# A change to a kernel

A Trainium2 kernel in raw Bass. Each change is traced through the code before it is run; then its result is given, and at the end why.

## The inputs

From the reference program:

~~~python
kernel_name = 'mk_prb_d1_jaxref_r8_723c67'
~~~

The reference program's inputs, by name, type and shape:

~~~text
L0_attn_x: float32 [8, 512, 128]
L0_attn_ln_g: float32 [128]
L0_attn_ln_b: float32 [128]
L0_attn_w_qkv: float32 [128, 384]
L0_attn_b_qkv: float32 [384]
L0_attn_w_rel: float32 [8, 16]
L0_attn_w_out: float32 [128, 128]
L0_attn_b_out: float32 [128]
L0_ffn_W_r: float32 [128, 128]
L0_ffn_W_k: float32 [128, 128]
L0_ffn_W_v: float32 [128, 128]
L0_ffn_mu_r: float32 [128]
L0_ffn_mu_k: float32 [128]
~~~

## The kernel

This version passes the check below. Parts that the changes do not touch are left out, as marked.

~~~python
from contextlib import ExitStack
import numpy as np
import concourse.bass as bass
from concourse import mybir
B, T, C, H, HD = 8, 512, 128, 16, 8
P = 128
TB = T // P
G = H // 4
STEPS = G * TB
LEAD = 6
HALF = 64
H2 = H // 2
Q_PARTS = (0, 1, 0)
K_PARTS = (0, 0, 1)
NPROD = len(Q_PARTS)
KREL = NPROD * HD
KMAX = 2 * KREL
KROWS = KMAX + 2
SCORE_HEADS = (0, 2, 1, 3)
MAX_HEADS = (1, 3, 0, 2)
VW = 32
WARM_UP = 10
AV_AFTER = {"first": 2, "middle": 1, "last": 2}
RING = 16
EARLY = 4
EPS = 1e-5
SCALE = HD ** -0.5
W_Q, W_K, W_V, W_R, W_KF, W_VF, W_O = range(7)
C_G, C_B, C_BQ, C_BK, C_MUR, C_MUK = range(6)
PLAN = {
# ... lines 31 to 47 left out
def plan(kind, unit, place):
    use = PLAN.get(unit, [None] * 3)[place]
    return None if use is None or use[1] in {"first": ("prev", "end"), "middle": ("end",), "last": ("next",)}[kind] else use
def ring(early):
    banks = [0, 1, 2]
    for tile in range(3, 4 * STEPS):
        banks.append(banks[-2] if tile in early else 3 - banks[-1] - banks[-2])
    return tuple(banks)
MAX_BANKS = ring((6, 38))
SCORE_BANKS = ring((46, 54))
def since(banks, tile):
    back = 1
    while banks[(tile - back) % (4 * STEPS)] != banks[tile]:
        back += 1
    return back
DRAIN = 4 * (STEPS - LEAD)
DRAIN_BANKS = tuple(n for t in (3, 2, 1) for n in (SCORE_BANKS[DRAIN - t], 3 + MAX_BANKS[4 * STEPS - t]))
def drain_bank(tile):
    return DRAIN_BANKS[(tile - DRAIN) % len(DRAIN_BANKS)]
def rows_of(head, count):
    first = HALF * (head % 2)
    return slice(first, first + count)
def build(nc, x, weights, cols, rows, rel_in, k_rel, ident, out, scratch, rel_scratch, o_scratch, inv_scratch):
    fp32, fp32r, i32 = mybir.dt.float32, mybir.dt.float32r, mybir.dt.int32
    ALU, ACT, AX = mybir.AluOpType, mybir.ActivationFunctionType, mybir.AxisListType
    ctx = ExitStack()
    with ctx:
        def sb(name, shape, dt=fp32):
            return ctx.enter_context(nc.sbuf_tensor(name, shape, dt))
        def sem(name):
            return ctx.enter_context(nc.semaphore(name))
        w_sb = sb("w_sb", [P, 7, C])
# ... lines 80 to 86 left out
        x_all = sb("x_all", [P, B, TB, C])
        stats = sb("stats", [P, B, TB, 6])
        moments = sb("moments", [P, B * TB, 2])
        lnw = sb("lnw", [P, 2, B * TB])
        lny = sb("lny", [P, 2, B * TB])
        lnt = sb("lnt", [P, 2, B * TB])
# ... lines 93 to 98 left out
        rel_parts = sb("rel_parts", [P, 2, T], fp32r)
        full = [sb(f"full_{n}", [P, T]) for n in "qk"]
        parts = [sb(f"parts_{n}", [P, 2, T], fp32r) for n in "qk"]
        Q = sb("Q", [P, H2, T], fp32r)
        K = sb("K", [P, H2, T], fp32r)
        maxima = sb("maxima", [P, 2, 2, 2, 2, 8], fp32r)
        nm_rows = sb("nm_rows", [32, 2, P], fp32r)
        v_stage = sb("v_stage", [P, TB, C])
        V = sb("V", [P, TB, H, VW])
# ... lines 108 to 110 left out
        sums = sb("sums", [P, T // HD])
# ... lines 112 to 130 left out
        max_ps = ctx.enter_context(nc.psum_tensor("max_ps", [P, 3, T], fp32))
        sc_ps = ctx.enter_context(nc.psum_tensor("sc_ps", [P, 3, T], fp32))
        av_ps = ctx.enter_context(nc.psum_tensor("av_ps", [P, T], fp32))
        sh_ps = ctx.enter_context(nc.psum_tensor("sh_ps", [P, T], fp32))
# ... lines 135 to 137 left out
        def score_ps(tile, b):
            if isinstance(b, int) and b == B - 1 and tile >= DRAIN:
                n = drain_bank(tile)
                return sc_ps[:, n, :] if n < 3 else max_ps[:, n - 3, :]
            return sc_ps[:, SCORE_BANKS[tile], :]
        def product_of(n, b):
            return sc_ps[:, 0, :] if n == 1 and isinstance(b, int) and b == 0 else sh_ps[:, :]
        x_first_loaded = sem("x_first_loaded")
        x_early_loaded = sem("x_early_loaded")
        x_late_loaded = sem("x_late_loaded")
        cols_loaded = sem("cols_loaded")
        qk_weights_loaded = sem("qk_weights_loaded")
        weights_loaded = sem("weights_loaded")
        rel_loaded = sem("rel_loaded")
        rows_loaded = sem("rows_loaded")
        ident_loaded = sem("ident_loaded")
        kr_loaded = sem("kr_loaded")
        krel_loaded = [sem(f"krel{n}_loaded") for n in range(2)]
        rel_written = sem("rel_written")
        qrel_loaded = [sem(f"qrel{n}_loaded") for n in range(2)]
        scratch_written = [sem(f"scratch_{n}_written") for n in "qk"]
        slab_loaded = [sem(f"slab{g}_loaded") for g in range(G)]
        m_loaded = [sem(f"m{g}_loaded") for g in range(G)]
# ... lines 161 to 181 left out
        later_stats = sem("later_stats")
        newton_chain = sem("newton_chain")
# ... lines 184 to 188 left out
        full_ready = [sem(f"full_{n}_ready") for n in "qk"]
        high_ready = [sem(f"high_{n}_ready") for n in "qk"]
        parts_ready = [sem(f"parts_{n}_ready") for n in "qk"]
# ... lines 192 to 232 left out
        def bodies(eng, body):
            body("first", 0)
            with eng.Fori(1, B - 1) as b:
                body("middle", b)
            body("last", B - 1)
        def chain(eng, sem_, base):
            done = [base]
            def link(ins):
                ins.then_inc(sem_, 1)
                done[0] = done[0] + 1
                eng.wait_ge(sem_, done[0])
            return link
        def positive(v):
            return not isinstance(v, int) or v > 0
        def slab_loads(b):
            return 64 * (b + 1)
        def by_head(tensor):
            return tensor.rearrange("(p h r) t -> p r h t", p=2, r=KREL)
        def load_rows(eng, operand, base, tensor, heads, signal):
            for p in range(2):
                first = HALF * p + base
                eng.dma_start(operand[first:first + KREL, heads, :].bitcast(fp32),
                              by_head(tensor)[p, :, heads]).then_inc(signal, 16)
        def write_part(eng, tensor, src, of, part, signal):
            slots = [a for a, which in enumerate(of) if which == part]
            step = slots[1] - slots[0] if len(slots) > 1 else 1
            rows_of_part = tensor.rearrange("(c a) t -> c a t", a=NPROD)[:, slots[0]:slots[-1] + 1:step, :]
            eng.dma_start(rows_of_part, src[:, part:part + 1, :].bitcast(fp32).to_broadcast([P, len(slots), T])).then_inc(signal, 16)
        def settle(eng):
            eng.sem_inc(waited, 1)
        @block.sync
        def _(sp):
# ... lines 265 to 267 left out
            def load_slab(g):
                for n, operand in enumerate((Q, K)):
                    load_rows(sp, operand, 0, scratch[n], slice(2 * g, 2 * g + 2), slab_loaded[g])
            def load_m(g, b):
                after = (b - 1) * 4 * STEPS + 16 * (g + 1)
                if positive(after):
                    sp.wait_ge(score_tile, after)
                    settle(sp)
                sp.wait_ge(m_rows_ready, 4 * b + g + 1)
                settle(sp)
                for p in range(2):
                    first = HALF * p + KMAX
                    sp.dma_start(Q[first:first + 2, 2 * g:2 * g + 2, :].bitcast(fp32),
                                 nm_rows[16 * p:16 * (p + 1), g % 2, :].bitcast(fp32)).then_inc(m_loaded[g], 16)
            def slab(g, b):
                after = (b - 1) * 4 * STEPS + 16 * (g + 1)
                if positive(after):
                    sp.wait_ge(score_tile, after)
                    settle(sp)
                load_slab(g)
            raw = o_scratch.rearrange("(h w) t -> h w t", w=VW)
            def write_o(g, b):
                sp.wait_ge(o_raw_ready, 4 * b + g + 1)
                settle(sp)
                if g == 0 and positive(b):
                    sp.wait_ge(o_loaded, 32 * b)
                    settle(sp)
                sp.dma_start(o_scratch[P * g:P * (g + 1)], o_raw[:, :]).then_inc(o_written, 16)
# ... lines 296 to 309 left out
            def load_o(b):
                sp.wait_ge(inv_written, 16 * (b + 1))
                settle(sp)
                if positive(b):
                    sp.wait_ge(oT_ready, b)
                    settle(sp)
                sp.dma_start(oC[:, :], raw[:, 0:HD, :]).then_inc(o_loaded, 16)
                sp.dma_start(invC[:, :], inv_scratch[:, None, :].to_broadcast([H, HD, T])).then_inc(o_loaded, 16)
            def store(b):
                sp.wait_ge(y_ready, b + 1)
                settle(sp)
                sp.dma_start(out[bass.ds(b, 1)].rearrange("o (j p) c -> p (o j) c", p=P), y_sb[:, :, :]).then_inc(y_stored, 16)
            sp.dma_start(x_all[:, 0], x[0].rearrange("(j p) c -> p j c", p=P)).then_inc(x_first_loaded, 16)
            sp.dma_start(rel_sb[:, :], rel_in).then_inc(rel_loaded, 16)
            sp.dma_start(idf[:, :], ident).then_inc(ident_loaded, 16)
            sp.dma_start(kr_sb[:, :], k_rel).then_inc(kr_loaded, 16)
            sp.dma_start(w_sb[:, 0:W_V, :], weights[:, 0:W_V, :]).then_inc(qk_weights_loaded, 16)
            sp.dma_start(x_all[:, 1:EARLY], x[1:EARLY].rearrange("b (j p) c -> p b j c", p=P)).then_inc(x_early_loaded, 16)
            sp.dma_start(x_all[:, EARLY:], x[EARLY:].rearrange("b (j p) c -> p b j c", p=P)).then_inc(x_late_loaded, 16)
            def load_krel(hs, signal):
                for p in range(2):
                    first = HALF * p + KREL
                    sp.dma_start(K[first:first + KROWS - KREL, hs, :].bitcast(fp32),
                                 kr_sb[:, None, :].to_broadcast([KROWS - KREL, hs.stop - hs.start, T])).then_inc(signal, 16)
            first, others = slice(0, 2), slice(2, H2)
            sp.wait_ge(kr_loaded, 16)
            load_krel(first, krel_loaded[0])
            sp.wait_ge(rel_high_ready, 1)
            write_part(sp, rel_scratch, rel_parts, Q_PARTS, 0, rel_written)
            sp.wait_ge(rel_parts_ready, 1)
            write_part(sp, rel_scratch, rel_parts, Q_PARTS, 1, rel_written)
            sp.wait_ge(high_ready[0], 1)
            write_part(sp, scratch[0], parts[0], Q_PARTS, 0, scratch_written[0])
            sp.wait_ge(parts_ready[0], 1)
            write_part(sp, scratch[0], parts[0], Q_PARTS, 1, scratch_written[0])
            sp.dma_start(w_sb[:, W_V:, :], weights[:, W_V:, :]).then_inc(weights_loaded, 16)
            sp.wait_ge(rel_written, 32)
            load_rows(sp, Q, KREL, rel_scratch, first, qrel_loaded[0])
            sp.wait_ge(scratch_written[0], 32)
            load_rows(sp, Q, 0, scratch[0], first, slab_loaded[0])
            sp.wait_ge(scratch_written[1], 32)
            load_slab(1)
            load_krel(others, krel_loaded[1])
            load_rows(sp, Q, KREL, rel_scratch, others, qrel_loaded[1])
            load_slab(2)
            load_slab(3)
            load_m(0, 0)
            def body(kind, b):
                if kind != "first":
                    write_o(3, b - 1)
                    load_sums(b - 1)
                if kind == "last":
                    load_m(1, b)
                    write_inv(b - 1)
                    load_o(b - 1)
                    load_m(2, b)
                    load_m(3, b)
                    store(b - 1)
                    return
                for g in range(G):
                    sp.wait_ge(slab_loaded[g], slab_loads(b))
                    settle(sp)
                load_m(1, b)
                sp.wait_ge(parts_ready[0], b + 2)
                settle(sp)
                write_scratch(0)
                if kind != "first":
                    write_inv(b - 1)
                sp.wait_ge(parts_ready[1], b + 2)
                settle(sp)
                write_scratch(1)
                if kind != "first":
                    load_o(b - 1)
                load_m(2, b)
                for n in range(2):
                    sp.wait_ge(scratch_written[n], 32 * (b + 2))
                    settle(sp)
                slab(0, b + 1)
                write_o(0, b)
                slab(1, b + 1)
                write_o(1, b)
                load_m(3, b)
                slab(2, b + 1)
                write_o(2, b)
                if kind != "first":
                    store(b - 1)
                load_m(0, b + 1)
                slab(3, b + 1)
# ... lines 398 to 404 left out
        def _(pe):
# ... lines 406 to 440 left out
            def use(name, b):
                if name == "inv":
                    return
                name, _, half = name.partition(".")
                if half != "b":
                    take_bank(name, b)
                if name == "xnT":
                    transposes(xn_tok[:, :, :].rearrange(flat), xnT_made, xn_ready, 4 * b)
                elif name == "xaT":
                    transposes(xa_tok[:, :, :].rearrange(flat), xaT_made, xa_ready, 4 * b)
                elif name == "q":
                    pe.wait_ge(xaT_ready, b + 1)
                    by_channel(W_Q, xaT, q_made, half)
                elif name == "k":
                    by_channel(W_K, xaT, k_made, half)
                elif name == "v":
                    by_token(xaT, W_V, v_made, half)
                elif name == "r":
                    pe.wait_ge(xr_ready, b + 1)
                    by_token(xrT, W_R, r_made, half)
                elif name == "kf":
                    pe.wait_ge(xk_ready, b + 1)
                    by_channel(W_KF, xkT, kf_made, half)
                elif name == "kv":
                    pe.wait_ge(kact_ready, b + 1)
                    by_token(kact, W_VF, kv_made, half)
                elif name[0] == "m":
                    g = int(name[1])
                    pe.wait_ge(m_split, 4 * b + g + 1)
                    nc.tensor.transpose(sh_m, maxima[:, g % 2, 1].rearrange("p h a c -> p (h a c)").bitcast(fp32),
                                        idf[:, :]).then_inc(m_made, 1)
                elif name == "out":
                    pe.wait_ge(oT_ready, b + 1)
                    by_token(oT, W_O, out_made, half)
                else:
                    pe.wait_ge(o_raw_ready, 4 * b + int(name[1]) + 1)
                    transposes(o_raw, o_made)
            def max_tile_of(tile, b):
                g, i = tile // 16, tile % 16 // 4
                head = 4 * g + MAX_HEADS[tile % 4]
                n = b * 4 * STEPS + tile
                if tile % 16 == 0:
                    pe.wait_ge(slab_loaded[g], slab_loads(b))
                    if isinstance(b, int) and b == 0 and g < 2:
                        pe.wait_ge(krel_loaded[g], 32)
                        pe.wait_ge(qrel_loaded[g], 32)
                free = n - since(MAX_BANKS, tile) + 1
                if positive(free):
                    pe.wait_ge(rows_maxed, free)
                part = rows_of(head, KMAX)
                nc.tensor.matmul(max_ps[:, MAX_BANKS[tile], :], Q[part, head // 2, i * P:(i + 1) * P], K[part, head // 2, :],
                                 start=True, stop=True).then_inc(max_tile, 1)
            def score_tile_of(s, b, i):
                g, kt = s // 4, s % 4
                n = b * 4 * STEPS + 4 * s + i
                if kt == 0 and i == 0:
                    pe.wait_ge(m_loaded[g], 32 * (b + 1))
                tile = 4 * s + i
                if not isinstance(b, int) or b < B - 1 or tile < DRAIN:
                    free = n - since(SCORE_BANKS, tile) + 1
                    if positive(free):
                        pe.wait_ge(probs_ready, free)
                elif tile >= DRAIN + len(DRAIN_BANKS):
                    pe.wait_ge(probs_ready, n - len(DRAIN_BANKS) + 1)
                elif drain_bank(tile) < 3:
                    last = max(t for t in range(DRAIN) if SCORE_BANKS[t] == drain_bank(tile))
                    pe.wait_ge(probs_ready, b * 4 * STEPS + last + 1)
                else:
                    last = max(t for t in range(4 * STEPS) if MAX_BANKS[t] == drain_bank(tile) - 3)
                    pe.wait_ge(rows_maxed, b * 4 * STEPS + last + 1)
                head = 4 * g + SCORE_HEADS[i]
                part = rows_of(head, KROWS)
                nc.tensor.matmul(score_ps(tile, b), K[part, head // 2, kt * P:(kt + 1) * P], Q[part, head // 2, :],
                                 start=True, stop=True).then_inc(score_tile, 1)
            def av(s, b):
                g, kt = s // 4, s % 4
                pe.wait_ge(probs_ready, b * 4 * STEPS + 4 * s + 4)
                if kt == 0:
                    pe.wait_ge(v_ready, 4 * b + g + 1)
# ... lines 520 to 522 left out
                    last = nc.tensor.matmul(av_ps[VW * hg:VW * (hg + 1), :], V[:, kt, 4 * g + hg, :],
                                            probs[:, (4 * s + i) % RING, :], start=kt == 0, stop=kt == TB - 1)
                last.then_inc(av_step, 1)
            def keep_warm(count):
                for _ in range(count):
                    nc.tensor.transpose(av_ps[:, 0:P], idf[:, :], idf[:, :])
            pe.wait_ge(rel_loaded, 16)
            nc.tensor.matmul(sc_ps[:, 1, :], rel_sb[:, 0:P], rel_sb[:, P:], start=True, stop=True).then_inc(rel_made, 1)
            pe.wait_ge(ident_loaded, 16)
            keep_warm(WARM_UP)
# ... lines 533 to 535 left out
            use("q", 0)
            nc.tensor.matmul(sc_ps[:, 0, :], w_sb[:, W_K, :], xaT[:, :], start=True, stop=True).then_inc(k_made, 1)
            use("xnT", 0)
            keep_warm(40)
            pe.wait_ge(parts_ready[1], 1)
            pe.wait_ge(rel_full_ready, 1)
            pe.wait_ge(weights_loaded, 16)
            between = {2: "v", 6: "r", 10: "kf", 16: "m0", 20: "kv"}
            for t in range(4 * LEAD):
                max_tile_of(t, 0)
                if t in between:
                    use(between[t], 0)
            def body(kind, b):
                of = {"prev": b - 1, "this": b, "next": b + 1, "end": b}
                last_use[:] = "kv", b
                for s in range(STEPS):
                    for i in range(4):
                        ahead = 4 * (s + LEAD) + i
                        if ahead < 4 * STEPS:
                            max_tile_of(ahead, b)
                        elif kind != "last":
                            max_tile_of(ahead - 4 * STEPS, b + 1)
                        score_tile_of(s, b, i)
                        if i == AV_AFTER[kind] and s > 0:
                            av(s - 1, b)
                        elif i == AV_AFTER[kind] and kind != "first":
                            av(STEPS - 1, b - 1)
                        if i < 3 and plan(kind, s, i) is not None:
                            name, whose = plan(kind, s, i)
                            use(name, of[whose])
# ... lines 566 to 586 left out
        def _(act):
# ... lines 588 to 660 left out
            act.wait_ge(rel_made, 1)
            nc.scalar.activation(rel_full[:, :], sc_ps[:, 1, :], ACT.Identity, scale=1.0 / SCALE).then_inc(rel_full_ready, 1)
            for name in ("xaT", "q", "k"):
                read_out(name, 0)
            for part, done in enumerate((high_ready, parts_ready)):
                act.wait_ge(done[1], 1)
                write_part(act, scratch[1], parts[1], K_PARTS, part, scratch_written[1])
            read_out("xnT", 0)
            act.wait_ge(scratch_written[1], 32)
            load_rows(act, K, 0, scratch[1], slice(0, 2), slab_loaded[0])
            for name in ("v", "r", "kf", "m0", "kv"):
                read_out(name, 0)
            def body(kind, b):
                of = {"prev": b - 1, "this": b, "next": b + 1, "end": b}
                for s in range(STEPS):
                    for i in range(4):
                        exp_tile(s, b, i)
                        if i == AV_AFTER[kind] and s % 4 == 0 and s > 0:
                            read_av(s - 1, b)
                        elif i == AV_AFTER[kind] and s == 0 and kind != "first":
                            read_av(STEPS - 1, b - 1)
                        if i < 3 and plan(kind, s, i) is not None:
                            name, whose = plan(kind, s, i)
                            if not name.endswith(".a"):
                                read_out(name.removesuffix(".b"), of[whose])
# ... lines 686 to 696 left out
        def _(dve):
            ln = chain(dve, ln_chain, 0)
            def raw_statistics(bs):
                for b in bs:
                    for j in range(TB):
                        nc.vector.bn_stats(stats[:, b, j, :], x_all[:, b, j, :]).then_inc(stats_ready, 1)
            def scales(bs):
                return (a[:, :, bs[0] * TB:(bs[-1] + 1) * TB] for a in (lnw, lny, lnt))
            def statistics(bs):
                n0, n1 = bs[0] * TB, (bs[-1] + 1) * TB
                dve.wait_ge(stats_ready, n1)
                for n in range(n0, n1):
                    last = nc.vector.bn_aggr(moments[:, n, :], stats[:, n // TB, n % TB, :])
                ln(last)
                var = moments[:, n0:n1, 1]
                w, y, _ = scales(bs)
                nc.vector.tensor_scalar(lnw[:, 0, n0:n1], var, EPS, None, ALU.add)
                ln(nc.vector.tensor_scalar(lnw[:, 1, n0:n1], var, 1.0 + EPS, EPS * EPS, ALU.mult, ALU.add))
                ln(nc.vector.tensor_scalar(y.bitcast(i32), w.bitcast(i32), -0.5, float(0x5f3759df), ALU.mult, ALU.add))
# ... lines 716 to 721 left out
            def normalise(which):
                for j in range(TB):
                    nc.vector.tensor_scalar((xn_tok, xa_tok)[which][:, j, :], x_all[:, 0, j, :], moments[:, j, 0:1],
                                            lny[:, which, j:j + 1],
                                            ALU.subtract, ALU.mult).then_inc((xn_ready, xa_ready)[which], 1)
            def reduce_tile(tile, b):
                n = b * 4 * STEPS + tile
                pos, i = tile // 4, tile % 4
                g = pos // 4
                dve.wait_ge(max_tile, n + 1)
                hg = MAX_HEADS[i]
                col = 4 * (hg // 2) + pos % 4
                nc.vector.tensor_reduce(maxima[:, g % 2, 0, hg % 2, 0, col:col + 1].bitcast(fp32), max_ps[:, MAX_BANKS[tile], :], AX.X,
                                        ALU.max, negate=True).then_inc(rows_maxed, 1)
                if pos % 4 == 3 and i == 3:
                    split_maxima(g, b, n + 1)
            def split_maxima(g, b, reduced):
                dve.wait_ge(rows_maxed, reduced)
                before = 4 * b + g - 1
                if positive(before):
                    dve.wait_ge(m_made, before)
                of = maxima[:, g % 2, :, :, 0, :]
                nc.vector.tensor_reduce(of[:, 1], of[:, 0, :, :, None].bitcast(fp32), AX.X, ALU.max, negate=True).then_inc(m_high, 1)
                dve.wait_ge(m_high, 4 * b + g + 1)
                nc.vector.tensor_reduce(maxima[:, g % 2, 1, :, 1, :].bitcast(fp32), of.bitcast(fp32).rearrange("p w h c -> p h c w"),
                                        AX.X, ALU.add).then_inc(m_split, 1)
            def read_out(name, b):
                if name == "out":
                    dve.wait_ge(out_made, b + 1)
                    dve.wait_ge(res_ready, b + 1)
                    if positive(b):
                        dve.wait_ge(y_stored, 16 * b)
                    ins = nc.vector.tensor_tensor(y_sb[:, :, :], sh_tok, res[:, :, :], ALU.add)
                    ins.then_inc(y_ready, 1)
                elif name[0] == "m":
                    return
                elif name == "inv":
                    dve.wait_ge(sums_loaded, 16 * (b + 1))
                    if positive(b):
                        dve.wait_ge(inv_written, 16 * b)
                    nc.vector.reciprocal(inv[:, :], sums[:, :]).then_inc(inv_ready, 1)
                elif name[0] == "o":
                    g = int(name[1])
                    dve.wait_ge(o_made, g + 1)
                    nc.vector.reciprocal(rsum[:, g % 2], sh_heads[:, :, :, HD]).then_inc(rsum_ready, 1)
                    dve.wait_ge(rsum_ready, g + 1)
                    heads = o_n[:, :, :].rearrange("p j (h d) -> p j h d", d=HD)[:, :, 4 * g:4 * g + 4, :]
                    ins = nc.vector.tensor_tensor(heads, sh_heads[:, :, :, 0:HD],
                                                  rsum[:, g % 2][:, :, :, None].to_broadcast([P, TB, 4, HD]), ALU.mult)
                    ins.then_inc(o_n_ready, 1)
            dve.wait_ge(x_first_loaded, 16)
            raw_statistics([0])
            statistics([0])
            newton([0], 3)
            dve.wait_ge(cols_loaded, 16)
            normalise(1)
            normalise(0)
            dve.wait_ge(x_early_loaded, 16)
            raw_statistics(range(1, EARLY))
            for n in range(2):
                dve.wait_ge(high_ready[n], 1)
                bias = (C_BQ, C_BK)[n]
                nc.vector.scalar_tensor_tensor(parts[n][:, 1, :], product_of(n, 0), c_sb[:, bias:bias + 1],
                                               parts[n][:, 0, :].bitcast(fp32), ALU.add, ALU.subtract).then_inc(parts_ready[n], 1)
            dve.wait_ge(x_late_loaded, 16)
            raw_statistics(range(EARLY, B))
            statistics(range(1, B))
            dve.sem_inc(later_stats, 1)
            for t in range(4 * LEAD):
                reduce_tile(t, 0)
            def body(kind, b):
                of = {"prev": b - 1, "this": b, "next": b + 1, "end": b}
                for s in range(STEPS):
                    for i in range(4):
                        ahead = 4 * (s + LEAD) + i
                        if ahead < 4 * STEPS:
                            reduce_tile(ahead, b)
                        elif kind != "last":
                            reduce_tile(ahead - 4 * STEPS, b + 1)
                        if i < 3 and plan(kind, s, i) is not None:
                            name, whose = plan(kind, s, i)
                            if not name.endswith(".a"):
                                read_out(name.removesuffix(".b"), of[whose])
            bodies(dve, body)
            halves = [slice(2 * h, 2 * h + 2) for h in range(2)]
            dve.wait_ge(o_n_ready, 3)
            for h, blocks in enumerate(halves):
                dve.wait_ge(tail_made, h + 1)
                raw = max_ps[:, h, 0:2 * P].rearrange("p (j h w) -> p j h w", j=2, w=VW)
                nc.vector.reciprocal(rsum[:, 1, blocks], raw[:, :, :, HD]).then_inc(tail_rsum_ready, 1)
                dve.wait_ge(tail_rsum_ready, h + 1)
                heads = o_n[:, blocks, :].rearrange("p j (h d) -> p j h d", d=HD)[:, :, 12:16, :]
                nc.vector.tensor_tensor(heads, raw[:, :, :, 0:HD], rsum[:, 1, blocks][:, :, :, None].to_broadcast([P, 2, 4, HD]),
# ... lines 815 to 817 left out
            for h, (blocks, of) in enumerate(zip(halves, (max_ps[:, 2, :], sc_ps[:, 2, :]))):
                dve.wait_ge(tail_out_made, h + 1)
                nc.vector.tensor_tensor(y_sb[:, blocks], of[:, 0:2 * P].rearrange("p (j c) -> p j c", j=2), res[:, blocks],
                                        ALU.add).then_inc(tail_y_ready, 1)
        @block.gpsimd
        def _(pool):
            def cast(dst, src):
                settle(pool)
                return nc.gpsimd.tensor_scalar(dst, src, 1.0, 0.0, ALU.mult, ALU.add)
            def newton_others():
                pool.wait_ge(later_stats, 1)
                settle(pool)
                w, y, t = (a[:, :, TB:] for a in (lnw, lny, lnt))
                link = chain(pool, newton_chain, 0)
                for _ in range(3):
                    link(nc.gpsimd.tensor_tensor(t, y, y, ALU.mult))
                    link(nc.gpsimd.tensor_tensor(t, t, w, ALU.mult))
                    link(nc.gpsimd.tensor_scalar(t, t, -0.5, 1.5, ALU.mult, ALU.add))
                    link(nc.gpsimd.tensor_tensor(y, y, t, ALU.mult))
            def normalise(b):
                def by_token(a):
                    return a[:, :, None].to_broadcast([P, TB, C])
                tokens = bass.ds(b * TB, TB)
                nc.gpsimd.tensor_tensor(x_less_mean[:, :, :], x_all[:, bass.ds(b, 1)].rearrange("p o j c -> p (o j) c"),
                                        by_token(moments[:, tokens, 0]), ALU.subtract).then_inc(less_mean, 1)
                for which, dst, made, ready in ((1, xa_tok, xaT_made, xa_ready), (0, xn_tok, xnT_made, xn_ready)):
                    pool.wait_ge(less_mean, b)
                    pool.wait_ge(made, b)
                    settle(pool)
                    nc.gpsimd.tensor_tensor(dst[:, :, :], x_less_mean[:, :, :], by_token(lny[:, which, tokens]),
                                            ALU.mult).then_inc(ready, 4)
            def split(n, b):
                pool.wait_ge(full_ready[n], b)
                pool.wait_ge(scratch_written[n], 32 * b)
                p = parts[n]
                cast(p[:, 0, :], full[n][:, :]).then_inc(high_ready[n], 1)
                pool.wait_ge(high_ready[n], b + 1)
                nc.gpsimd.tensor_tensor(p[:, 1, :], full[n][:, :], p[:, 0, :].bitcast(fp32), ALU.subtract).then_inc(parts_ready[n], 1)
            def place_v(g, b):
                pool.wait_ge(v_staged, b + 1)
                after = (b - 1) * STEPS + 4 * (g + 1)
                if positive(after):
                    pool.wait_ge(av_step, after)
                cols_of = slice(4 * HD * g, 4 * HD * (g + 1))
                for j in range(TB):
                    last = nc.gpsimd.tensor_tensor(V[:, j, 4 * g:4 * g + 4, 0:HD],
                                                   v_stage[:, j, cols_of].rearrange("p (h d) -> p h d", d=HD),
                                                   row_sb[:, 0, cols_of].rearrange("p (h d) -> p h d", d=HD), ALU.add)
                last.then_inc(v_ready, 1)
# ... lines 867 to 880 left out
            def x_and_bias(b):
                if positive(b):
                    pool.wait_ge(res_next_ready, b)
                    settle(pool)
                nc.gpsimd.tensor_tensor(xb[:, :, :], x_all[:, bass.ds(b, 1)].rearrange("p o j c -> p (o j) c"),
                                        row_sb[:, 1:2, :].to_broadcast([P, TB, C]), ALU.add).then_inc(xb_ready, 1)
            def gate_of(b):
                pool.wait_ge(th_ready, b + 1)
                if positive(b):
                    pool.wait_ge(ffn_ready, b)
                settle(pool)
                nc.gpsimd.tensor_scalar(gate[:, :, :], th[:, :, :], 0.5, 0.5, ALU.mult, ALU.add).then_inc(gate_ready, 1)
            def square(b):
                pool.wait_ge(relu_ready, b + 1)
                if positive(b):
                    pool.wait_ge(kv_made, b)
                nc.gpsimd.tensor_tensor(kact[:, :], relu[:, :], relu[:, :], ALU.mult).then_inc(kact_ready, 1)
# ... lines 898 to 931 left out
            pool.wait_ge(rel_full_ready, 1)
            cast(rel_parts[:, 0, :], rel_full[:, :]).then_inc(rel_high_ready, 1)
            pool.wait_ge(rel_high_ready, 1)
            nc.gpsimd.tensor_tensor(rel_parts[:, 1, :], rel_full[:, :], rel_parts[:, 0, :].bitcast(fp32),
                                    ALU.subtract).then_inc(rel_parts_ready, 1)
            mix(0)
            newton_others()
            pool.wait_ge(rows_loaded, 16)
            place_v(0, 0)
            gate_of(0)
            square(0)
            normalise(1)
            for g in range(1, G):
                place_v(g, 0)
            x_and_bias(0)
            gated(0)
            residual(0)
            def body(kind, b):
                if kind == "middle":
                    normalise(b + 1)
                if kind != "first":
                    place_v(3, b)
                    gate_of(b)
                    gated(b)
                    residual(b)
                if kind != "last":
                    split(0, b + 1)
                    split(1, b + 1)
                    mix(b + 1)
                if kind != "first":
                    normalise_o(b - 1)
                if kind != "last":
                    place_v(0, b + 1)
                    square(b + 1)
                hand_over(b)
                if kind != "last":
                    x_and_bias(b + 1)
                    place_v(1, b + 1)
                    place_v(2, b + 1)
            bodies(pool, body)
def kernel(L0_attn_x, L0_attn_ln_g, L0_attn_ln_b, L0_attn_w_qkv, L0_attn_b_qkv, L0_attn_w_rel, L0_attn_w_out,
           L0_attn_b_out, L0_ffn_W_r, L0_ffn_W_k, L0_ffn_W_v, L0_ffn_mu_r, L0_ffn_mu_k):
    import concourse.bacc as bacc
# ... lines 975 to 978 left out
    def by_half(m):
        return np.moveaxis(m.reshape(*m.shape[:-2], H2, 2, HD), -2, -3).reshape(*m.shape[:-2], C)
    weights = np.stack([by_half(w[:, 0]), by_half(w[:, 1]), w[:, 2].reshape(C, C), a(L0_ffn_W_r).T,
                        a(L0_ffn_W_k).T, a(L0_ffn_W_v).T, a(L0_attn_w_out)], axis=1)
# ... lines 983 to 992 left out
        for which in range(2):
# ... lines 994 to 1006 left out
    aps = {n: nc.dram_tensor(n, v.shape, mybir.dt.from_np(v.dtype), kind="ExternalInput").ap() for n, v in ins.items()}
    out = nc.dram_tensor("out", (B, T, C), mybir.dt.float32, kind="ExternalOutput").ap()
    scratch = nc.dram_tensor("scratch", (2, NPROD * C, T), mybir.dt.float32, kind="Internal").ap()
    rel_scratch = nc.dram_tensor("rel_scratch", (NPROD * C, T), mybir.dt.float32, kind="Internal").ap()
    o_scratch = nc.dram_tensor("o_scratch", (G * P, T), mybir.dt.float32, kind="Internal").ap()
    inv_scratch = nc.dram_tensor("inv_scratch", (H, T), mybir.dt.float32, kind="Internal").ap()
# ... lines 1013 to 1016 left out
~~~

## The check

Each version is built for the chip and then run in the instruction-level simulator with its race detector on. The run must end, and the outputs must be finite and agree with the reference within bounds. A version can fail by a data race, a semaphore race, a deadlock, NaN or inf, wrong values, a read of memory that it has not written, or a refusal by the build. The simulator fills memory that was never written with NaN and refuses most reads of bytes that still belong to an earlier tile.

## Change 1, to the kernel above

~~~diff
--- before.py
+++ after.py
@@ -23,6 +23,7 @@
 AV_AFTER = {"first": 2, "middle": 1, "last": 2}
 RING = 16
 EARLY = 4
+LATE_STEPS = (3, 4, 7, 8, 11)
 EPS = 1e-5
 SCALE = HD ** -0.5
 W_Q, W_K, W_V, W_R, W_KF, W_VF, W_O = range(7)
@@ -48,20 +49,15 @@
 def plan(kind, unit, place):
     use = PLAN.get(unit, [None] * 3)[place]
     return None if use is None or use[1] in {"first": ("prev", "end"), "middle": ("end",), "last": ("next",)}[kind] else use
-def ring(early):
-    banks = [0, 1, 2]
-    for tile in range(3, 4 * STEPS):
-        banks.append(banks[-2] if tile in early else 3 - banks[-1] - banks[-2])
-    return tuple(banks)
-MAX_BANKS = ring((6, 38))
-SCORE_BANKS = ring((46, 54))
-def since(banks, tile):
+def bank(tile):
+    return 1 if tile == 4 * STEPS - 1 else tile % 3
+def since_bank(tile):
     back = 1
-    while banks[(tile - back) % (4 * STEPS)] != banks[tile]:
+    while bank((tile - back) % (4 * STEPS)) != bank(tile):
         back += 1
     return back
 DRAIN = 4 * (STEPS - LEAD)
-DRAIN_BANKS = tuple(n for t in (3, 2, 1) for n in (SCORE_BANKS[DRAIN - t], 3 + MAX_BANKS[4 * STEPS - t]))
+DRAIN_BANKS = (1, 3, 2, 5, 0, 4)
 def drain_bank(tile):
     return DRAIN_BANKS[(tile - DRAIN) % len(DRAIN_BANKS)]
 def rows_of(head, count):
@@ -139,7 +135,7 @@
             if isinstance(b, int) and b == B - 1 and tile >= DRAIN:
                 n = drain_bank(tile)
                 return sc_ps[:, n, :] if n < 3 else max_ps[:, n - 3, :]
-            return sc_ps[:, SCORE_BANKS[tile], :]
+            return sc_ps[:, bank(tile), :]
         def product_of(n, b):
             return sc_ps[:, 0, :] if n == 1 and isinstance(b, int) and b == 0 else sh_ps[:, :]
         x_first_loaded = sem("x_first_loaded")
@@ -152,9 +148,12 @@
         rows_loaded = sem("rows_loaded")
         ident_loaded = sem("ident_loaded")
         kr_loaded = sem("kr_loaded")
-        krel_loaded = [sem(f"krel{n}_loaded") for n in range(2)]
-        rel_written = sem("rel_written")
-        qrel_loaded = [sem(f"qrel{n}_loaded") for n in range(2)]
+        krel_loaded = [sem(f"krel{n}_loaded") for n in range(3)]
+        first_rel_written = sem("first_rel_written")
+        other_rel_written = sem("other_rel_written")
+        qrel_loaded = [sem(f"qrel{n}_loaded") for n in range(3)]
+        first_written = [sem(f"first_{n}_written") for n in "qk"]
+        others_written = [sem(f"others_{n}_written") for n in "qk"]
         scratch_written = [sem(f"scratch_{n}_written") for n in "qk"]
         slab_loaded = [sem(f"slab{g}_loaded") for g in range(G)]
         m_loaded = [sem(f"m{g}_loaded") for g in range(G)]
@@ -258,6 +257,16 @@
             step = slots[1] - slots[0] if len(slots) > 1 else 1
             rows_of_part = tensor.rearrange("(c a) t -> c a t", a=NPROD)[:, slots[0]:slots[-1] + 1:step, :]
             eng.dma_start(rows_of_part, src[:, part:part + 1, :].bitcast(fp32).to_broadcast([P, len(slots), T])).then_inc(signal, 16)
+        def write_heads(eng, tensor, src, of, part, heads, signal):
+            slots = [a for a, which in enumerate(of) if which == part]
+            step = slots[1] - slots[0] if len(slots) > 1 else 1
+            by_channel = tensor.rearrange("(c a) t -> c a t", a=NPROD)
+            for p in range(2):
+                channels = slice(HALF * p + HD * heads.start, HALF * p + HD * heads.stop)
+                eng.dma_start(by_channel[channels, slots[0]:slots[-1] + 1:step, :],
+                              src[channels, part:part + 1, :].bitcast(fp32).to_broadcast(
+                                  [HD * (heads.stop - heads.start), len(slots), T])).then_inc(signal, 16)
+        FIRST, OTHERS = slice(0, 2), slice(2, H2)
         def settle(eng):
             eng.sem_inc(waited, 1)
         @block.sync
@@ -324,36 +333,45 @@
             sp.dma_start(idf[:, :], ident).then_inc(ident_loaded, 16)
             sp.dma_start(kr_sb[:, :], k_rel).then_inc(kr_loaded, 16)
             sp.dma_start(w_sb[:, 0:W_V, :], weights[:, 0:W_V, :]).then_inc(qk_weights_loaded, 16)
+            sp.dma_start(w_sb[:, W_V:, :], weights[:, W_V:, :]).then_inc(weights_loaded, 16)
             sp.dma_start(x_all[:, 1:EARLY], x[1:EARLY].rearrange("b (j p) c -> p b j c", p=P)).then_inc(x_early_loaded, 16)
-            sp.dma_start(x_all[:, EARLY:], x[EARLY:].rearrange("b (j p) c -> p b j c", p=P)).then_inc(x_late_loaded, 16)
             def load_krel(hs, signal):
                 for p in range(2):
                     first = HALF * p + KREL
                     sp.dma_start(K[first:first + KROWS - KREL, hs, :].bitcast(fp32),
                                  kr_sb[:, None, :].to_broadcast([KROWS - KREL, hs.stop - hs.start, T])).then_inc(signal, 16)
-            first, others = slice(0, 2), slice(2, H2)
+            second, last_groups = slice(2, 4), slice(4, H2)
             sp.wait_ge(kr_loaded, 16)
-            load_krel(first, krel_loaded[0])
+            load_krel(FIRST, krel_loaded[0])
             sp.wait_ge(rel_high_ready, 1)
-            write_part(sp, rel_scratch, rel_parts, Q_PARTS, 0, rel_written)
+            write_heads(sp, rel_scratch, rel_parts, Q_PARTS, 0, FIRST, first_rel_written)
             sp.wait_ge(rel_parts_ready, 1)
-            write_part(sp, rel_scratch, rel_parts, Q_PARTS, 1, rel_written)
+            write_heads(sp, rel_scratch, rel_parts, Q_PARTS, 1, FIRST, first_rel_written)
             sp.wait_ge(high_ready[0], 1)
-            write_part(sp, scratch[0], parts[0], Q_PARTS, 0, scratch_written[0])
+            write_heads(sp, scratch[0], parts[0], Q_PARTS, 0, FIRST, first_written[0])
             sp.wait_ge(parts_ready[0], 1)
-            write_part(sp, scratch[0], parts[0], Q_PARTS, 1, scratch_written[0])
-            sp.dma_start(w_sb[:, W_V:, :], weights[:, W_V:, :]).then_inc(weights_loaded, 16)
-            sp.wait_ge(rel_written, 32)
-            load_rows(sp, Q, KREL, rel_scratch, first, qrel_loaded[0])
-            sp.wait_ge(scratch_written[0], 32)
-            load_rows(sp, Q, 0, scratch[0], first, slab_loaded[0])
-            sp.wait_ge(scratch_written[1], 32)
+            write_heads(sp, scratch[0], parts[0], Q_PARTS, 1, FIRST, first_written[0])
+            sp.wait_ge(first_rel_written, 64)
+            load_rows(sp, Q, KREL, rel_scratch, FIRST, qrel_loaded[0])
+            sp.wait_ge(first_written[0], 64)
+            load_rows(sp, Q, 0, scratch[0], FIRST, slab_loaded[0])
+            sp.wait_ge(slab_loaded[0], 64)
+            for part in range(2):
+                write_heads(sp, rel_scratch, rel_parts, Q_PARTS, part, OTHERS, other_rel_written)
+            for part in range(2):
+                write_heads(sp, scratch[0], parts[0], Q_PARTS, part, OTHERS, others_written[0])
+            load_krel(second, krel_loaded[1])
+            sp.wait_ge(other_rel_written, 64)
+            load_rows(sp, Q, KREL, rel_scratch, second, qrel_loaded[1])
+            for n in range(2):
+                sp.wait_ge(others_written[n], 64)
             load_slab(1)
-            load_krel(others, krel_loaded[1])
-            load_rows(sp, Q, KREL, rel_scratch, others, qrel_loaded[1])
+            load_krel(last_groups, krel_loaded[2])
+            load_rows(sp, Q, KREL, rel_scratch, last_groups, qrel_loaded[2])
+            load_m(0, 0)
             load_slab(2)
             load_slab(3)
-            load_m(0, 0)
+            sp.dma_start(x_all[:, EARLY:], x[EARLY:].rearrange("b (j p) c -> p b j c", p=P)).then_inc(x_late_loaded, 16)
             def body(kind, b):
                 if kind != "first":
                     write_o(3, b - 1)
@@ -382,7 +400,7 @@
                     load_o(b - 1)
                 load_m(2, b)
                 for n in range(2):
-                    sp.wait_ge(scratch_written[n], 32 * (b + 2))
+                    sp.wait_ge(scratch_written[n], 32 * (b + 1))
                     settle(sp)
                 slab(0, b + 1)
                 write_o(0, b)
@@ -481,14 +499,14 @@
                 n = b * 4 * STEPS + tile
                 if tile % 16 == 0:
                     pe.wait_ge(slab_loaded[g], slab_loads(b))
-                    if isinstance(b, int) and b == 0 and g < 2:
+                    if isinstance(b, int) and b == 0 and g < 3:
                         pe.wait_ge(krel_loaded[g], 32)
                         pe.wait_ge(qrel_loaded[g], 32)
-                free = n - since(MAX_BANKS, tile) + 1
+                free = n - since_bank(tile) + 1
                 if positive(free):
                     pe.wait_ge(rows_maxed, free)
                 part = rows_of(head, KMAX)
-                nc.tensor.matmul(max_ps[:, MAX_BANKS[tile], :], Q[part, head // 2, i * P:(i + 1) * P], K[part, head // 2, :],
+                nc.tensor.matmul(max_ps[:, bank(tile), :], Q[part, head // 2, i * P:(i + 1) * P], K[part, head // 2, :],
                                  start=True, stop=True).then_inc(max_tile, 1)
             def score_tile_of(s, b, i):
                 g, kt = s // 4, s % 4
@@ -497,16 +515,16 @@
                     pe.wait_ge(m_loaded[g], 32 * (b + 1))
                 tile = 4 * s + i
                 if not isinstance(b, int) or b < B - 1 or tile < DRAIN:
-                    free = n - since(SCORE_BANKS, tile) + 1
+                    free = n - since_bank(tile) + 1
                     if positive(free):
                         pe.wait_ge(probs_ready, free)
                 elif tile >= DRAIN + len(DRAIN_BANKS):
                     pe.wait_ge(probs_ready, n - len(DRAIN_BANKS) + 1)
                 elif drain_bank(tile) < 3:
-                    last = max(t for t in range(DRAIN) if SCORE_BANKS[t] == drain_bank(tile))
+                    last = max(t for t in range(DRAIN) if bank(t) == drain_bank(tile))
                     pe.wait_ge(probs_ready, b * 4 * STEPS + last + 1)
                 else:
-                    last = max(t for t in range(4 * STEPS) if MAX_BANKS[t] == drain_bank(tile) - 3)
+                    last = max(t for t in range(4 * STEPS) if bank(t) == drain_bank(tile) - 3)
                     pe.wait_ge(rows_maxed, b * 4 * STEPS + last + 1)
                 head = 4 * g + SCORE_HEADS[i]
                 part = rows_of(head, KROWS)
@@ -523,6 +541,13 @@
                     last = nc.tensor.matmul(av_ps[VW * hg:VW * (hg + 1), :], V[:, kt, 4 * g + hg, :],
                                             probs[:, (4 * s + i) % RING, :], start=kt == 0, stop=kt == TB - 1)
                 last.then_inc(av_step, 1)
+            def unread(tile, parity):
+                g, i = tile // 16, tile % 16 // 4
+                pair = 2 * g + MAX_HEADS[tile % 4] // 2
+                part = slice(HALF * parity, HALF * parity + KMAX)
+                nc.tensor.matmul((av_ps[:, :], sc_ps[:, 2, :])[parity], Q[part, pair, i * P:(i + 1) * P], K[part, pair, :], start=True, stop=True)
+            def beside(tile):
+                unread(tile, 1 - MAX_HEADS[tile % 4] % 2)
             def keep_warm(count):
                 for _ in range(count):
                     nc.tensor.transpose(av_ps[:, 0:P], idf[:, :], idf[:, :])
@@ -536,18 +561,19 @@
             use("q", 0)
             nc.tensor.matmul(sc_ps[:, 0, :], w_sb[:, W_K, :], xaT[:, :], start=True, stop=True).then_inc(k_made, 1)
             use("xnT", 0)
-            keep_warm(40)
+            keep_warm(52)
             pe.wait_ge(parts_ready[1], 1)
             pe.wait_ge(rel_full_ready, 1)
             pe.wait_ge(weights_loaded, 16)
-            between = {2: "v", 6: "r", 10: "kf", 16: "m0", 20: "kv"}
+            between = {2: "v", 5: "r", 8: "kf", 13: "kv", 16: "m0"}
             for t in range(4 * LEAD):
                 max_tile_of(t, 0)
+                beside(t)
                 if t in between:
                     use(between[t], 0)
             def body(kind, b):
                 of = {"prev": b - 1, "this": b, "next": b + 1, "end": b}
-                last_use[:] = "kv", b
+                last_use[:] = ("m0" if kind == "first" else "kv"), b
                 for s in range(STEPS):
                     for i in range(4):
                         ahead = 4 * (s + LEAD) + i
@@ -664,11 +690,14 @@
                 read_out(name, 0)
             for part, done in enumerate((high_ready, parts_ready)):
                 act.wait_ge(done[1], 1)
-                write_part(act, scratch[1], parts[1], K_PARTS, part, scratch_written[1])
+                write_heads(act, scratch[1], parts[1], K_PARTS, part, FIRST, first_written[1])
             read_out("xnT", 0)
-            act.wait_ge(scratch_written[1], 32)
-            load_rows(act, K, 0, scratch[1], slice(0, 2), slab_loaded[0])
-            for name in ("v", "r", "kf", "m0", "kv"):
+            act.wait_ge(first_written[1], 64)
+            load_rows(act, K, 0, scratch[1], FIRST, slab_loaded[0])
+            act.wait_ge(slab_loaded[0], 64)
+            for part in range(2):
+                write_heads(act, scratch[1], parts[1], K_PARTS, part, OTHERS, others_written[1])
+            for name in ("v", "r", "kf", "kv", "m0"):
                 read_out(name, 0)
             def body(kind, b):
                 of = {"prev": b - 1, "this": b, "next": b + 1, "end": b}
@@ -731,7 +760,7 @@
                 dve.wait_ge(max_tile, n + 1)
                 hg = MAX_HEADS[i]
                 col = 4 * (hg // 2) + pos % 4
-                nc.vector.tensor_reduce(maxima[:, g % 2, 0, hg % 2, 0, col:col + 1].bitcast(fp32), max_ps[:, MAX_BANKS[tile], :], AX.X,
+                nc.vector.tensor_reduce(maxima[:, g % 2, 0, hg % 2, 0, col:col + 1].bitcast(fp32), max_ps[:, bank(tile), :], AX.X,
                                         ALU.max, negate=True).then_inc(rows_maxed, 1)
                 if pos % 4 == 3 and i == 3:
                     split_maxima(g, b, n + 1)
@@ -776,19 +805,27 @@
             dve.wait_ge(cols_loaded, 16)
             normalise(1)
             normalise(0)
-            dve.wait_ge(x_early_loaded, 16)
-            raw_statistics(range(1, EARLY))
             for n in range(2):
                 dve.wait_ge(high_ready[n], 1)
                 bias = (C_BQ, C_BK)[n]
                 nc.vector.scalar_tensor_tensor(parts[n][:, 1, :], product_of(n, 0), c_sb[:, bias:bias + 1],
                                                parts[n][:, 0, :].bitcast(fp32), ALU.add, ALU.subtract).then_inc(parts_ready[n], 1)
-            dve.wait_ge(x_late_loaded, 16)
-            raw_statistics(range(EARLY, B))
-            statistics(range(1, B))
+            dve.wait_ge(x_early_loaded, 16)
+            raw_statistics(range(1, EARLY))
+            statistics(range(1, EARLY))
             dve.sem_inc(later_stats, 1)
             for t in range(4 * LEAD):
                 reduce_tile(t, 0)
+            def late_statistics(step):
+                if step in LATE_STEPS:
+                    n = LATE_STEPS.index(step)
+                    if n == 0:
+                        dve.wait_ge(x_late_loaded, 16)
+                    if n < B - EARLY:
+                        raw_statistics([EARLY + n])
+                    else:
+                        statistics(range(EARLY, B))
+                        dve.sem_inc(later_stats, 1)
             def body(kind, b):
                 of = {"prev": b - 1, "this": b, "next": b + 1, "end": b}
                 for s in range(STEPS):
@@ -802,6 +839,8 @@
                             name, whose = plan(kind, s, i)
                             if not name.endswith(".a"):
                                 read_out(name.removesuffix(".b"), of[whose])
+                        if kind == "first" and i == 0:
+                            late_statistics(s)
             bodies(dve, body)
             halves = [slice(2 * h, 2 * h + 2) for h in range(2)]
             dve.wait_ge(o_n_ready, 3)
@@ -824,11 +863,11 @@
             def cast(dst, src):
                 settle(pool)
                 return nc.gpsimd.tensor_scalar(dst, src, 1.0, 0.0, ALU.mult, ALU.add)
-            def newton_others():
-                pool.wait_ge(later_stats, 1)
+            def newton_later(bs, round_):
+                pool.wait_ge(later_stats, round_ + 1)
                 settle(pool)
-                w, y, t = (a[:, :, TB:] for a in (lnw, lny, lnt))
-                link = chain(pool, newton_chain, 0)
+                w, y, t = (a[:, :, bs[0] * TB:(bs[-1] + 1) * TB] for a in (lnw, lny, lnt))
+                link = chain(pool, newton_chain, 12 * round_)
                 for _ in range(3):
                     link(nc.gpsimd.tensor_tensor(t, y, y, ALU.mult))
                     link(nc.gpsimd.tensor_tensor(t, t, w, ALU.mult))
@@ -848,7 +887,11 @@
                                             ALU.mult).then_inc(ready, 4)
             def split(n, b):
                 pool.wait_ge(full_ready[n], b)
-                pool.wait_ge(scratch_written[n], 32 * b)
+                if isinstance(b, int) and b == 1:
+                    pool.wait_ge(first_written[n], 64)
+                    pool.wait_ge(others_written[n], 64)
+                else:
+                    pool.wait_ge(scratch_written[n], 32 * (b - 1))
                 p = parts[n]
                 cast(p[:, 0, :], full[n][:, :]).then_inc(high_ready[n], 1)
                 pool.wait_ge(high_ready[n], b + 1)
@@ -935,12 +978,12 @@
             nc.gpsimd.tensor_tensor(rel_parts[:, 1, :], rel_full[:, :], rel_parts[:, 0, :].bitcast(fp32),
                                     ALU.subtract).then_inc(rel_parts_ready, 1)
             mix(0)
-            newton_others()
+            newton_later(range(1, EARLY), 0)
             pool.wait_ge(rows_loaded, 16)
+            normalise(1)
+            square(0)
+            gate_of(0)
             place_v(0, 0)
-            gate_of(0)
-            square(0)
-            normalise(1)
             for g in range(1, G):
                 place_v(g, 0)
             x_and_bias(0)
@@ -968,6 +1011,8 @@
                     x_and_bias(b + 1)
                     place_v(1, b + 1)
                     place_v(2, b + 1)
+                if kind == "first":
+                    newton_later(range(EARLY, B), 1)
             bodies(pool, body)
 def kernel(L0_attn_x, L0_attn_ln_g, L0_attn_ln_b, L0_attn_w_qkv, L0_attn_b_qkv, L0_attn_w_rel, L0_attn_w_out,
            L0_attn_b_out, L0_ffn_W_r, L0_ffn_W_k, L0_ffn_W_v, L0_ffn_mu_r, L0_ffn_mu_k):
~~~

### Trace

1. Hunks in order.
- `LATE_STEPS` is added.
- `ring`, `MAX_BANKS`, `SCORE_BANKS`, `since` become `bank`, `since_bank`; `DRAIN_BANKS` is a literal. Banks of max_ps and sc_ps.
- Semaphores: `krel_loaded`, `qrel_loaded` grow to 3; `first_*`, `other*_written` are new; `rel_written` goes.
- `write_heads`, `FIRST`, `OTHERS`: part of scratch and rel_scratch per DMA.
- SP prologue: split writes, weights earlier, late x last, `load_m(0, 0)` before slabs 2 and 3; `scratch_written` threshold drops by 32.
- PE: bank names, `unread`/`beside` into av_ps and sc_ps bank 2, new `between`, `last_use`.
- ACT prologue: split writes, extra wait, kv before m0.
- DVE: statistics of batches 4 to 7 move into the first body.
- Pool: Newton in two rounds, `split` waits, prologue reordered.

2. Banks. STEPS is 16, so there are 64 tiles per batch. `bank` gives tiles 60 to 63: 0, 1, 2, 1, then 0, 1, 2 in the next batch. `since_bank`: tile 63 gives 2 (tile 61), tile 0 gives 4 (60), tile 1 gives 2 (63), tile 2 gives 4 (62), a middle tile 3. `free = n - since_bank(tile) + 1` is the count once that earlier tile has been read. For n = 64, free = 61, so tile 60 is reduced. Does the back distance of 2 deadlock? PE tile n needs DVE's reduce of n-2. DVE reaches that after the read-out at n-3, whose producer PE issued before tile n. It does not.

3. Drain. DRAIN is 40. The sequence is sc1, max0, sc2, max2, sc0, max1. Tile 40 waits the last score in bank 1, tile 37; 42 waits 38; 44 waits 39. Tile 41 waits max tile 60, 43 waits 62, 45 waits 63. All max tiles are issued by s = 9, before tile 40. From tile 46, `n - 6 + 1` releases the tile six back, the same bank. The tail's readers of max_ps and sc_ps use PE lines that are left out; those lines are unchanged.

4. `write_heads` addressing. Row = 3·channel + a. `by_head` uses row = (8p + h)·24 + r, and channel 64p + 8h + d gives the same number. FIRST covers channels 0-15 and 64-79; OTHERS covers 16-63 and 80-127. Q_PARTS part 0 gives slots 0, 2, step 2; part 1 slot 1. K_PARTS part 0 gives slots 0, 1; part 1 slot 2. All rows are written.

5. Counts. Each `write_heads` is 2 DMAs, so two parts give 64, matching every `wait_ge(..., 64)`. The Trainium skill's DMA page says only the full increment means all data has landed, and these waits ask for the full total. slab_loaded[0] gets 32 from SP's Q and 32 from ACT's K: 64. `krel_loaded[g]` and `qrel_loaded[g]` get 32 each; index 1 covers head pairs 2-3, index 2 head pairs 4-7, so g = 3 follows from g = 2's wait on the same engine.

6. Does any first load read unwritten scratch? Q's FIRST load waits `first_written[0]`, ACT's K load waits `first_written[1]`. `load_slab(1)` to `(3)` follow both `others_written` waits; their qrel loads follow `other_rel_written`. All covered.

7. Scratch counting. `scratch_written` now starts at 0. Body b writes batch b+1, two parts of 16 under the old count, so 32(b+1) after body b, which matches the SP wait. `write_scratch` is partly left out. `split(n, 2)` waits 32, the body-0 writes of parts; `split(n, 1)` is called with the integer 1 and waits both prologue semaphores, closing the WAR on `parts`. The rewrite of scratch still waits every `slab_loaded` first.

8. Wait cycle in the prologue? ACT waits slab_loaded[0]; SP's Q load needs parts_ready[0] and rel parts, made by DVE and Pool from ACT results already produced (rel_full, q, k). `load_m(0, 0)` needs m0, made after tile 16, whose slab 1, krel 1 and qrel 1 are issued before `load_m`. Slab 2 is first needed at tile 32, s = 2, but score tile 0 needs only m_loaded[0]. No cycle.

9. kv now at tile 13 waits kact_ready 1, from Pool `square(0)`, behind `newton_later(…, 0)` and `normalise(1)`. Newton waits later_stats 1, which DVE gives before its reduce loop. `normalise(1)` waits xaT_made and xnT_made of batch 0, issued earlier by PE. `square` waits relu_ready from kf at tile 8. Every producer precedes the wait. ACT's list has the same v, r, kf, kv, m0 order, and `last_use` for the first body is m0, the actual last user of sh_ps. `take_bank` is partly left out; both names were already used as predecessors.

10. `unread` operands. Rows 0-47 or 64-111 of pair 2g + head//2. Both halves p are loaded by the slab, krel and qrel waits; tile 16 waits for g = 1 in `max_tile_of` before `beside`. Rows 48-49, written by `load_m`, are not read. Stationary is 48×128, moving 48×512, output one bank: legal.

11. Row-tile conflict? The PSUM page of the Trainium skill warns that TensorE writes from different row tiles into one bank collide. Parity 0 always goes to av_ps and parity 1 to sc_ps bank 2, while the real tile goes to max_ps. Each bank sees one row tile among these. Tile 0: real parity 1 in max bank 0, unread parity 0 in av_ps. Tile 2: real parity 0, unread parity 1 in sc2. Score tile 2 uses head 1, parity 1, the same row tile as the filler. Nothing reads sc2 or av_ps between; the k product lies in sc0 and rel in sc1. The later real groups use `start=True`, and matmuls complete in program order.

12. Late statistics. Steps 3, 4, 7, 8 do batches 4 to 7; step 11 aggregates. stats_ready: 4 + 12 = 16 for the early wait, then 32 for `n1 = 32`. x_late_loaded is waited at step 3. SP issues that load after the slabs, without waiting on step 3.

13. Newton round 1: chain base 12 equals round 0's 3·4 increments; columns 16:32, disjoint from 4:16. later_stats goes 1, then 2, both from DVE in order. Is it in time? Pool runs it at the end of body 0. `normalise(4)` comes in body 3 and `x_and_bias(4)` in body 3, after it. Pool's wait for DVE step 11 cannot block PE there: place_v(2, 1) already waits av_step 12, and the preceding `split` calls fed batch 1. While DVE writes lny columns 16:32, `normalise(1)` reads 4:8: different bytes.

14. DVE moving `raw_statistics` behind the split of q and k only brings parts_ready earlier. `normalise(1)` before `place_v` uses no staged v. Early w_sb loading writes columns nobody has used yet, and PE still waits weights_loaded.

15. Forecast: no fault is found. The riskiest new access is the filler matmul into sc_ps bank 2 and av_ps; `(av_ps[:, :], sc_ps[:, 2, :])[parity]` keeps one row tile per bank, and no reader exists before a later `start=True` write. Remaining doubt lies in left-out lines. The version is expected to pass.

Verdict before the run: it passes the check (chance of passing: 83 in 100).

### Result

The version passed the check. It also gave the right result on a Trainium2 chip.

## Why change 1 passed

A near version failed with a data race:

~~~text
PsumBankConflict: PSUM bank conflict (core 0): PE WRITE(av_ps) and the earlier PE WRITE(av_ps) both use PSUM bank 6, partitions 0-31, and nothing orders them: the earlier instruction is PE instruction #81 and engine PE is only synchronized with PE instructions through #25. PSUM collision: two Tensor Engine matmuls from different row tiles (stationary operands at SBUF partitions 0 and 64, tiling mode 64x128) write the same PSUM bank quadrant (partitions 0-127 and 0-127) without ordering. The PE array runs different row tiles of one tiling mode concurrently; on trn2 this is NRT error 1004 (PSUM_COLLISION) at 4 or more fp32 columns per matmul and silently wrong sums at 1-2 columns.
[cut]
~~~

From that version to this one:

~~~diff
--- before.py
+++ after.py
@@ -542,11 +542,11 @@
                                             probs[:, (4 * s + i) % RING, :], start=kt == 0, stop=kt == TB - 1)
                 last.then_inc(av_step, 1)
-            def unread(tile, parity, dst):
+            def unread(tile, parity):
                 g, i = tile // 16, tile % 16 // 4
                 pair = 2 * g + MAX_HEADS[tile % 4] // 2
                 part = slice(HALF * parity, HALF * parity + KMAX)
-                nc.tensor.matmul(dst, Q[part, pair, i * P:(i + 1) * P], K[part, pair, :], start=True, stop=True)
+                nc.tensor.matmul((av_ps[:, :], sc_ps[:, 2, :])[parity], Q[part, pair, i * P:(i + 1) * P], K[part, pair, :], start=True, stop=True)
             def beside(tile):
-                unread(tile, 1 - MAX_HEADS[tile % 4] % 2, av_ps[:, :])
+                unread(tile, 1 - MAX_HEADS[tile % 4] % 2)
             def keep_warm(count):
                 for _ in range(count):
~~~

The riskiest place is the new filler matmul that `beside(t)` issues after each of the 24 prologue max tiles. `MAX_HEADS = (1, 3, 0, 2)` makes the filler use parity 0 (rows 0-47) beside tiles 0 and 1, and parity 1 (rows 64-111) beside tiles 2 and 3, then repeat. The destination `(av_ps[:, :], sc_ps[:, 2, :])[parity]` gives each row tile its own bank.

The near version passed `av_ps[:, :]` as `dst` for both parities. Its message names two PE writes to av_ps, bank 6, with stationary operands at SBUF partitions 0 and 64, tiling mode 64x128, and nothing ordering them. The pair is likely the fillers beside tiles 1 and 2: for tile 2 `free` is 2 - 4 + 1 = -1, so no `rows_maxed` wait falls between them.

The deciding rule stands both on the skill's PSUM page and in the message: different row tiles of one tiling mode must not write one bank quadrant at the same time, and software must order them.

The real max tiles do alternate row tiles within a max_ps bank, but `pe.wait_ge(rows_maxed, free)` orders those. In sc_ps bank 2 the first score tile after the fillers is tile 2, head 1, parity 1, the fillers' own row tile.

The trace in hindsight. The forecast was right. Step 11 decided it, by following the parity into the destination bank. One sentence there is too wide: "Each bank sees one row tile among these" holds for av_ps and sc_ps bank 2 during the fillers, but not for max_ps. Tile 0 (head 1, rows from 64) and tile 3 (head 2, rows from 0) both use max bank 0, and the `rows_maxed` wait, 3 - 3 + 1 = 1, separates them.

The recounted banks, thresholds and drain order hold. Steps 3, 7 and 9 lean partly on left-out lines (the tail, `write_scratch`, `take_bank`). The result settles those doubts for the checker, and the chip run gave the right result.

To carry over. When a change adds matmuls whose results nobody reads, list each one's stationary start partition against its PSUM bank. Two row tiles of one tiling mode writing one bank quadrant need separate banks or quadrants, or operands that start on the same partition, or a wait or an explicit drain between them, even though both run on the Tensor engine.
